# A change to a kernel

A Trainium2 kernel in raw Bass. Each change is traced through the code before it is run; then its result is given, and at the end why.

## The inputs

From the reference program:

~~~python
kernel_name = 'mk_sandwich_d1_jaxref_r8_5a9215'
_drawn_inputs = setup_inputs
def setup_inputs(seed: int=0):
    np.random.seed(seed)
    _w = jnp.asarray
    def _L0_attn_setup():
        import jax, jax.numpy as jnp
        import numpy as np
        NUM_HEADS = 16
        WINDOW_SIZE = 32
        key = jax.random.key(seed)
        ks = jax.random.split(key, 5)
        B, S, H = (2, 256, 128)
        scale = 0.02
        return {'x': jax.random.normal(ks[0], (B, S, H), dtype=jnp.float32), 'Wq': jax.random.normal(ks[1], (H, H), dtype=jnp.float32) * scale, 'bq': jnp.zeros((H,), dtype=jnp.float32), 'Wk': jax.random.normal(ks[2], (H, H), dtype=jnp.float32) * scale, 'bk': jnp.zeros((H,), dtype=jnp.float32), 'Wv': jax.random.normal(ks[3], (H, H), dtype=jnp.float32) * scale, 'bv': jnp.zeros((H,), dtype=jnp.float32), 'Wo': jax.random.normal(ks[4], (H, H), dtype=jnp.float32) * scale, 'bo': jnp.zeros((H,), dtype=jnp.float32)}
    _L0_attn_in = _L0_attn_setup()
    def _L0_ffn_setup():
        import jax, jax.numpy as jnp
        import numpy as np
        B, S, H = (2, 256, 128)
        I = 64
        E_R, E_Z = (32, 8)
        E_T = E_R + E_Z
        K = 6
        SCALE = 2.5
        W_INIT = 0.02
        key = jax.random.key(seed)
        k0, k1, k2, k3 = jax.random.split(key, 4)
        return {'hidden_states': jax.random.normal(k0, (B, S, H), jnp.float32), 'classifier_weight': jax.random.normal(k1, (E_T, H), jnp.float32) * W_INIT, 'e_score_correction_bias': jnp.zeros((E_T,), jnp.float32), 'gate_up_proj': jax.random.normal(k2, (E_T, 2 * I, H), jnp.float32) * W_INIT, 'down_proj': jax.random.normal(k3, (E_R, H, I), jnp.float32) * W_INIT}
    _L0_ffn_in = _L0_ffn_setup()
    _d = {'L0_attn_x': _L0_attn_in['x'], 'L0_attn_Wq': _L0_attn_in['Wq'], 'L0_attn_bq': _L0_attn_in['bq'], 'L0_attn_Wk': _L0_attn_in['Wk'], 'L0_attn_bk': _L0_attn_in['bk'], 'L0_attn_Wv': _L0_attn_in['Wv'], 'L0_attn_bv': _L0_attn_in['bv'], 'L0_attn_Wo': _L0_attn_in['Wo'], 'L0_attn_bo': _L0_attn_in['bo'], 'L0_ffn_classifier_weight': _L0_ffn_in['classifier_weight'], 'L0_ffn_e_score_correction_bias': _L0_ffn_in['e_score_correction_bias'], 'L0_ffn_gate_up_proj': _L0_ffn_in['gate_up_proj'], 'L0_ffn_down_proj': _L0_ffn_in['down_proj']}
    _x0 = _d['L0_attn_x']
    _d['L0_attn_x'] = jax.random.normal(jax.random.fold_in(jax.random.key(seed), 1), (4, 512, 128), dtype=_x0.dtype)
    del _x0
    return _d
def setup_inputs(seed=0):
    import zlib
    import numpy as np
    out = dict(_drawn_inputs(seed))
    spreads = {'L0_attn_bq': (0.0, 0.8),
     'L0_attn_bk': (0.0, 0.8),
     'L0_attn_bv': (0.0, 0.1),
     'L0_attn_bo': (0.0, 0.1),
     'L0_ffn_e_score_correction_bias': (0.0, 0.1)}
    factors = {'L0_attn_Wq': 8.0,
     'L0_attn_Wk': 8.0,
     'L0_ffn_classifier_weight': 8.0,
     'L0_ffn_gate_up_proj': 8.0,
     'L0_ffn_down_proj': 8.0}
    for name, (base, spread) in spreads.items():
        noise = np.random.default_rng([zlib.crc32(name.encode()), seed]).standard_normal(out[name].shape)
        drawn = base * np.exp(spread * noise) if base else spread * noise
        out[name] = jnp.asarray(drawn.astype(out[name].dtype))
    for name, factor in factors.items():
        out[name] = (out[name] * factor).astype(out[name].dtype)
    return out
~~~

## The kernel

This version passes the check below. Parts that the changes do not touch are left out, as marked.

~~~python
from contextlib import ExitStack
import numpy as np
import concourse.bass as bass
from concourse import mybir
from concourse.alu_op_type import AluOpType as ALU
ACT = mybir.ActivationFunctionType
F32 = mybir.dt.float32
F32R = mybir.dt.float32r
F16 = mybir.dt.float16
BF16 = mybir.dt.bfloat16
AX_X = mybir.AxisListType.X
P = 128
HEADS, HD = 16, 8
HG = 4
HPG = HEADS // HG
HALF_W = 16
QB = 32
KW = QB + 2 * HALF_W
NEG = -1e30
EPS = 1e-5
EXPERTS, ROUTED, TOPK = 40, 32, 6
# ... lines 22 to 24 left out
TAKEN, SENTINEL = 3e38, -3e38
def shape_constants(S):
    nb = S // QB
    ident = np.eye(P, dtype=np.float32)
    p = np.arange(P)
    own_head = ((p[:, None] // HD) % HPG == np.arange(HPG)).astype(np.float32)
    table = np.concatenate([ident, own_head], axis=1)
    q = p % QB
    band = np.zeros((P, nb, KW), np.float32)
    for b in range(nb):
        query, key = b * QB + q[:, None], b * QB - HALF_W + np.arange(KW)[None, :]
# ... lines 36 to 42 left out
    return table, band.reshape(P, nb * KW), selector.reshape(P, PAIRS * P)
def build_block(nc, x, Wq, bq, Wk, bk, Wv, bv, Wo, bo, cls_w, cls_bias, w_gu, w_down, table, band, selector, out):
    NSEQ, S, _ = x.shape
    TILES = S // P
    NB = S // QB
    NC = NB + 1
    PAD = HALF_W
    SK = S + 2 * PAD
    HC = HD + 1
    GW = HPG * HC
    PARTS = 3
    HALF = NB // 2
    HT = TILES // 2
    STAGES = [(hf, gp) for hf in range(2) for gp in range(HG // 2)]
    NSTAGE = len(STAGES)
# ... lines 58 to 63 left out
    POOL_SETS, DVE_SETS = 10, 3
    scale = 1.0 / float(np.sqrt(HD))
    with ExitStack() as ctx:
        def sb(name, shape, dt=F32):
            return ctx.enter_context(nc.sbuf_tensor(name, shape, dt))
# ... lines 69 to 73 left out
        score_ps = ctx.enter_context(nc.psum_tensor("score_ps", [P, 2, 512], F32))
        work_a, work_b = bank("work_a"), bank("work_b")
        score_flat = score_ps[:].rearrange("p a c -> p (a c)")
        turn_ps = (gate_ps, up_ps, route_ps, y_ps)
        table_sb = sb("table_sb", [P, P + HPG])
        ident, own_head = table_sb[:, 0:P], table_sb[:, P:P + HPG]
        ident_bf = sb("ident_bf", [P, P], BF16)
        select = sb("select", [P, PAIRS * P], F32R)
        band_bf = sb("band_bf", [P, NB * KW], BF16)
        minus_half, minus_one, eps_sb = (sb(n, [P, TILES]) for n in ("minus_half", "minus_one", "eps_sb"))
        wq_sb, wk_sb, wv_sb, wo_sb = (sb(n, [P, P]) for n in ("wq_sb", "wk_sb", "wv_sb", "wo_sb"))
        bq_sb, bk_sb, bv_sb = (sb(n, [P, 1]) for n in ("bq_sb", "bk_sb", "bv_sb"))
        bv_wide, bo_wide, out_bias = (sb(n, [P, P]) for n in ("bv_wide", "bo_wide", "out_bias"))
        cls_sb, cls_t = sb("cls_sb", [EXPERTS, P]), sb("cls_t", [P, EXPERTS])
# ... lines 88 to 94 stand in the diff
        x_stats, a_stats, y_stats = (sb(n, [P, TILES, 6]) for n in ("x_stats", "a_stats", "y_stats"))
        x_moments, a_moments, y_moments = (sb(n, [P, TILES, 2]) for n in ("x_moments", "a_moments", "y_moments"))
# ... lines 97 to 103 stand in the diff
        qk_parts = sb("qk_parts", [PARTS * QB, 2, HG, SK], F16)
        PART_PAIRS = (slice(1, 3), slice(1, 4, 2), slice(0, 3, 2))
        q_own = sb("q_own", [PARTS * QB, HG, NB, HPG, QB], F16)
# ... lines 107 to 117 stand in the diff
        r_shift, r_exp, r_score, r_scaled, r_weight = (
            sb(n, [P, TILES, EXPERTS]) for n in ("r_shift", "r_exp", "r_score", "r_scaled", "r_weight"))
        r_biased, r_marked = (sb(n, [P, TILES, EXPERTS + 2]) for n in ("r_biased", "r_marked"))
        top8 = sb("top8", [P, TILES, 8])
        route_hl = sb("route_hl", [P, TILES, P], F32R)
        route_t = sb("route_t", [P, S], F32R)
        pair_sb = sb("pair_sb", [P, 3, 2, S])
# ... lines 125 to 140 left out
        dve_consts = sem("dve_consts")
# ... lines 142 to 144 left out
        x_moments_ready, x_rstd_ready, xn_ready, xn_turned, xn_t_ready, q_done, k_done, v_done = map(sem, (
            "x_moments_ready", "x_rstd_ready", "xn_ready", "xn_turned", "xn_t_ready", "q_done", "k_done", "v_done"))
        q_hi_ready, k_hi_ready, q_lo_ready, k_lo_ready, qk_parts_in, q_own_ready = map(sem, (
            "q_hi_ready", "k_hi_ready", "q_lo_ready", "k_lo_ready", "qk_parts_in", "q_own_ready"))
        v_rows_ready, v_own_in, scores_done, shifted_ready, probs_ready, probs_t_ready = map(sem, (
            "v_rows_ready", "v_own_in", "scores_done", "shifted_ready", "probs_ready", "probs_t_ready"))
        pv_done, heads_ready, heads_turned, heads_t_ready, attn_done = map(sem, (
            "pv_done", "heads_ready", "heads_turned", "heads_t_ready", "attn_done"))
        attn_var_ready, x1_var_ready, attn_rstd_ready, x1_rstd_ready, x2_ready = map(sem, (
            "attn_var_ready", "x1_var_ready", "attn_rstd_ready", "x1_rstd_ready", "x2_ready"))
        x2_turned, x2_t_ready, x2_hi_ready, x2_lo_ready = map(sem, (
            "x2_turned", "x2_t_ready", "x2_hi_ready", "x2_lo_ready"))
        logits_done, r_shift_ready, r_exp_ready, zero_w_ready, route_ready, route_turned, route_t_ready = map(sem, (
            "logits_done", "r_shift_ready", "r_exp_ready", "zero_w_ready", "route_ready", "route_turned",
# ... lines 159 to 162 left out
        y_t_ready, y_turned, y_moments_ready, y_rstd_ready, ffn_n_ready = map(sem, (
            "y_t_ready", "y_turned", "y_moments_ready", "y_rstd_ready", "ffn_n_ready"))
        def turn_target(n, gu, down):
            if n < GU_TURNS:
                return gu[:, 2 * n:2 * n + 2].rearrange("p a s m -> p (a s m)")
            n -= GU_TURNS
            return down[:, 4 * n:4 * n + 4].rearrange("p a m -> p (a m)")
        def at_least(eng, signal, count):
            if not (isinstance(count, int) and count <= 0):
                eng.wait_ge(signal, count)
        SLOTS = [*LATE, *EARLY]
        TURN_FROM = -4
        def pair_of(slot, late, early):
            return (late, slot + PAIRS) if slot < 0 else (early, slot)
        def run_steps(eng, step):
            step(0, None, None, None)
            step(1, 0, None, 0)
            with eng.Fori(2, NSEQ) as a:
                step(a, a - 1, a - 2, a - 1)
            step(None, NSEQ - 1, NSEQ - 2, NSEQ - 1)
            step(None, None, NSEQ - 1, None)
        block = ctx.enter_context(nc.Block())
        @block.sync
        def _(sp):
            def load_x(a):
                at_least(sp, xn_ready, TILES * a)
                sp.dma_start(x_sb[:], x[bass.ds(a, 1)].rearrange("a (j p) h -> p (a j) h", p=P)).then_inc(x_in, 16)
            def part_queries_keys(a):
                sp.wait_ge(q_lo_ready, a + 1)
                sp.wait_ge(k_lo_ready, a + 1)
                for part, pair in enumerate(PART_PAIRS):
                    for g in range(HG):
                        rows = slice(QB * g, QB * (g + 1))
                        sp.dma_start(qk_parts[QB * part:QB * (part + 1), :, g, :],
                                     qk_split[rows, pair, :]).then_inc(qk_parts_in, 16)
            def spread_values(a):
                sp.wait_ge(v_rows_ready, 2 * (a + 1))
                for c in range(4):
                    rows, n = slice(QB * c, QB * (c + 1)), len(range(c, NC, 4))
                    for h in range(HPG):
                        sp.dma_start(v_own[QB * h:QB * (h + 1), c:NC:4, h, :],
# ... lines 204 to 210 stand in the diff
            sp.dma_start(table_sb[:], table).then_inc(table_in, 16)
            for dst, src in ((wq_sb, Wq), (wk_sb, Wk)):
                sp.dma_start(dst[:], src).then_inc(front_in, 16)
            gu = w_gu[0:ROUTED].rearrange("(p e) (s i) h -> e i p s h", e=2, s=2)
            down = w_down.rearrange("e h i -> h e i")
            for half in range(2):
                pairs = slice(HP * half, HP * (half + 1))
                for e in range(2):
                    for s in range(2):
                        sp.dma_start(gu_rows[half][INNER * e:INNER * (e + 1), :, s, :],
                                     gu[e, :, pairs, s, :]).then_inc(gu_in, 16)
# ... lines 222 to 234 stand in the diff
            sets = [(minus_half[:], -0.5), (minus_one[:], -1.0), (eps_sb[:], EPS), (xn_t[:, 0:PAD], 0.0),
                    (xn_t[:, PAD + S:], 0.0), (qk_split[:, 0:2, S:], 0.0), (qk_split[:, 2:4, 0:PAD], 0.0),
                    (qk_split[:, 2:4, PAD + S:], 0.0), (r_biased[:], SENTINEL),
                    (route_hl[:, :, 2 * ROUTED:].bitcast(F32), 0.0)]
            assert len(sets) == POOL_SETS
            for dst, value in sets:
# ... lines 241 to 256 left out
            def attention_deviations(b):
                pool.wait_ge(attn_var_ready, b + 1)
                pool.tensor_tensor(a_rstd[:], a_var[:], minus_half[:], ALU.pow).then_inc(attn_rstd_ready, 1)
            def second_deviations(b):
                pool.wait_ge(x1_var_ready, b + 1)
# ... lines 262 to 268 left out
            def zero_experts(b):
                pool.wait_ge(zero_w_ready, b + 1)
                at_least(pool, kept_in, 16 * b)
                ordered(pool.tensor_tensor(zero_part, x2[:],
                                           zero_w[:].unsqueeze(2).broadcast_to([P, TILES, P]), ALU.mult))
            def hidden_low(e, p):
                n = e * PAIRS + p
                pool.wait_ge(h_hi_ready, n + 1)
                at_least(pool, down_done, n + 1 - HB)
                pool.tensor_tensor(h_lo[:, p % HB, :], hidden[:, p % 2, :], h_hi[:, p % HB, :].bitcast(F32),
                                   ALU.subtract).then_inc(h_lo_ready, 1)
            def tail_deviations(e):
                pool.wait_ge(y_moments_ready, e + 1)
                inverse_deviation(y_moments, y_var, y_neg, y_rstd, y_shift).then_inc(y_rstd_ready, 1)
# ... lines 283 to 290 left out
            def step(a, b, late, early):
                steps[0] = 0
                pool.sem_clear(pool_step)
                for slot in SLOTS:
                    e, p = pair_of(slot - 1, late, early)
                    if e is not None:
                        hidden_low(e, p)
                    if a is not None:
                        if slot == -8:
# ... lines 300 to 317 stand in the diff
                    keep()
            run_steps(pool, step)
            pool.wait_ge(out_done, 16 * NSEQ)
        @block.scalar
        def _(act):
            for dst, src in ((wv_sb, Wv), (bq_sb, bq.rearrange("(p a) -> p a", a=1)),
# ... lines 324 to 328 left out
            def turned_high(n):
                if 0 <= n < TURNS:
                    act.wait_ge(turned, n + 1)
                    act.activation(turn_target(n, gu_hi, down_hi), turn_ps[n % 4][:], ACT.Copy).then_inc(turned_hi, 1)
            def normalise(dst, src, r, sh, signal):
                for j in range(TILES):
                    act.activation(dst[:, j, :], src(j), ACT.Identity, bias=sh[:, j:j + 1],
                                   scale=r[:, j:j + 1]).then_inc(signal, 1)
            def first_norm(a):
                act.wait_ge(x_rstd_ready, a + 1)
                normalise(xn, lambda j: x_sb[:, j, :], x_rstd, x_shift, xn_ready)
            def take_xn(a):
                act.wait_ge(xn_turned, a + 1)
                if isinstance(a, int):
                    act.wait_ge(pool_consts, POOL_SETS)
                act.activation(xn_t[:, PAD:PAD + S], work_a[:], ACT.Copy).then_inc(xn_t_ready, 1)
            def queries(a):
                act.wait_ge(q_done, a + 1)
                act.activation(q_hi, work_b[:], ACT.Identity, bias=bq_sb[:, 0:1])
                act.activation(q_f[:], work_b[:], ACT.Identity, bias=bq_sb[:, 0:1]).then_inc(q_hi_ready, 1)
            def keys(a):
                act.wait_ge(k_done, a + 1)
                act.activation(k_hi, work_a[:], ACT.Identity, bias=bk_sb[:, 0:1])
                act.activation(k_f[:], work_a[:], ACT.Identity, bias=bk_sb[:, 0:1]).then_inc(k_hi_ready, 1)
            def values(a):
                act.wait_ge(v_done, a + 1)
                act.activation(v_rows[:, 0:TILES, :, 0:HD],
                               score_ps[:, 0, :].rearrange("p (j h d) -> p j h d", h=HEADS, d=HD),
                               ACT.Copy).then_inc(v_rows_ready, 1)
                act.activation(v_rows[0:QB, TILES, :, 0:HD],
                               score_ps[0:QB, 1, 0:P].rearrange("p (h d) -> p h d", d=HD),
                               ACT.Copy).then_inc(v_rows_ready, 1)
# ... lines 361 to 367 stand in the diff
            def take_x2(b):
                act.wait_ge(x2_turned, b + 1)
                act.activation(x2_t[:], score_ps[:, 0, :], ACT.Copy).then_inc(x2_t_ready, 1)
            def route_exp(b):
                act.wait_ge(r_shift_ready, b + 1)
                act.activation(r_exp[:], r_shift[:], ACT.Exp).then_inc(r_exp_ready, 1)
            def high_x2(b):
                act.wait_ge(x2_t_ready, b + 1)
                at_least(act, up_done, b * PAIRS)
                act.activation(x2_hi[:], x2_t[:], ACT.Copy).then_inc(x2_hi_ready, 1)
            def take_route(b):
                act.wait_ge(route_turned, b + 1)
                at_least(act, route_wide, b * PAIRS)
                act.activation(route_t[:], score_ps[:, 0, :], ACT.Copy).then_inc(route_t_ready, 1)
            def silu(e, p):
                n = e * PAIRS + p
                act.wait_ge(gate_done, n + 1)
                at_least(act, gated_ready, n - 1)
                act.activation(silu_sb[:, p % 2, :], gate_ps[:], ACT.Silu).then_inc(silu_ready, 1)
            def hidden_high(e, p):
                n = e * PAIRS + p
                act.wait_ge(hidden_ready, n + 1)
                at_least(act, down_done, n + 1 - HB)
                act.activation(h_hi[:, p % HB, :], hidden[:, p % 2, :], ACT.Copy).then_inc(h_hi_ready, 1)
            def take_y(e, a):
                act.wait_ge(down_done, (e + 1) * PAIRS)
                if a is not None:
                    act.wait_ge(k_lo_ready, a + 1)
                act.activation(y_t[:], y_ps[:], ACT.Copy).then_inc(y_t_ready, 1)
            def tail_norm(e):
                act.wait_ge(y_rstd_ready, e + 1)
# ... lines 399 to 419 stand in the diff
                            take_route(b)
                    if a is not None:
                        if slot == -7:
                            first_norm(a)
                        if slot == -6:
# ... lines 425 to 442 stand in the diff
        @block.vector
        def _(dve):
            steps = [0]
            def ordered(ins):
                steps[0] += 1
                ins.then_inc(dve_step, 1)
                dve.wait_ge(dve_step, steps[0])
            def turned_low(n):
                if 0 <= n < TURNS:
                    dve.wait_ge(turned_hi, n + 1)
                    dve.tensor_tensor(turn_target(n, gu_lo, down_lo), turn_ps[n % 4][:],
                                      turn_target(n, gu_hi, down_hi).bitcast(F32),
                                      ALU.subtract).then_inc(turned_lo, 1)
            def statistics(st, m, tile):
                for j in range(TILES):
                    last = dve.bn_stats(st[:, j, :], tile(j))
                ordered(last)
                for j in range(TILES):
                    last = dve.bn_aggr(m[:, j, :], st[:, j, :])
                return last
            def with_eps(v, m):
                return dve.tensor_scalar(v[:], m[:, :, 1], EPS, None, ALU.add)
            def normalise(dst, src, m):
                for j in range(TILES):
                    last = dve.tensor_scalar(dst[:, j, :], src[:, j, :], m[:, j, 0:1], a_rstd[:, j:j + 1],
                                             ALU.subtract, ALU.mult)
                return last
            def first_statistics(a):
                dve.wait_ge(x_in, 16 * (a + 1))
                statistics(x_stats, x_moments, lambda j: x_sb[:, j, :]).then_inc(x_moments_ready, 1)
            def own_queries(a, heads):
                dve.wait_ge(qk_parts_in, 16 * PARTS * HG * (a + 1))
                for h in heads:
                    dve.tensor_scalar(q_own[:, :, :, h, :],
# ... lines 477 to 489 stand in the diff
            def turn_probs(s, u):
# ... lines 491 to 506 stand in the diff
                with_eps(a_var, a_moments).then_inc(attn_var_ready, 1)
            def add_attention(b):
                dve.wait_ge(attn_rstd_ready, b + 1)
                ordered(normalise(attn, attn, a_moments))
                dve.wait_ge(x_again_in, 16 * (b + 1))
                at_least(dve, kept_in, 16 * b)
                ordered(dve.tensor_tensor(x1, x_again[:], attn[:], ALU.add))
                ordered(statistics(a_stats, a_moments, lambda j: x1[:, j, :]))
                with_eps(a_var, a_moments).then_inc(x1_var_ready, 1)
# ... lines 516 to 520 left out
            def route_shift(s):
# ... lines 522 to 524 left out
                dve.tensor_tensor(r_shift[:], logits, wide(r_max), ALU.subtract).then_inc(r_shift_ready, 1)
# ... lines 526 to 533 left out
            def choose(s):
                for j in range(TILES):
                    last = dve.max(top8[:, j, :], r_biased[:, j, 0:EXPERTS])
                ordered(last)
                ordered(dve.memset(top8[:, :, TOPK:8], SENTINEL))
                for j in range(TILES):
                    last = dve.match_replace(r_marked[:, j, :], top8[:, j, :], r_biased[:, j, :], TAKEN)
                ordered(last)
# ... lines 542 to 555 left out
            def weigh(e, p):
# ... lines 557 to 559 left out
                at_least(dve, h_lo_ready, n - 1)
                dve.tensor_tensor(hidden[:, p % 2, :], gated[:, p % 2, :], route_ps[:],
                                  ALU.mult).then_inc(hidden_ready, 1)
            def tail_statistics(e):
                dve.wait_ge(y_turned, e + 1)
                dve.wait_ge(kept_in, 16 * (e + 1))
                at_least(dve, out_done, 16 * e)
                ordered(dve.tensor_tensor(ffn, work_b[:].rearrange("p (j h) -> p j h", j=TILES),
                                          kept[:, 1], ALU.add))
                statistics(y_stats, y_moments, lambda j: ffn[:, j, :]).then_inc(y_moments_ready, 1)
            def step(a, b, late, early):
                steps[0] = 0
                dve.sem_clear(dve_step)
                for slot in SLOTS:
                    e, p = pair_of(slot - 1, late, early)
                    if e is not None:
                        weigh(e, p)
# ... lines 577 to 598 stand in the diff
                        if slot == -2:
                            route_scores(b)
                        if slot == -1:
                            choose(b)
# ... lines 603 to 630 stand in the diff
            def output_bias():
                dve.wait_ge(setup_pe, 1)
                dve.tensor_tensor(out_bias[:], score_ps[:, 0, 0:P], bo_wide[:], ALU.add).then_inc(setup_done, 1)
                dve.tensor_copy(cls_t[:], score_ps[:, 1, 0:EXPERTS]).then_inc(setup_done, 1)
# ... lines 635 to 641 stand in the diff
            def turn_weights(n):
                if not 0 <= n < TURNS:
                    return
                at_least(pe, turned_hi, n - 3)
                at_least(pe, turned_lo, n - 3)
                if n < GU_TURNS:
                    if n % (GU_TURNS // 2) == 0:
                        pe.wait_ge(gu_in, 128)
                    half, first = divmod(2 * n, HP)
                    tiles = [gu_rows[half][:, first + i // 2, i % 2, :] for i in range(4)]
                else:
                    pe.wait_ge(down_in, 32)
                    half, first = divmod(4 * (n - GU_TURNS), HP)
                    tiles = [down_rows[half][:, first + i, :] for i in range(4)]
                for i, t in enumerate(tiles):
                    last = pe.transpose(turn_ps[n % 4][:, P * i:P * (i + 1)], t, ident)
                last.then_inc(turned, 1)
            def turn_tiles(ps, src):
                for j in range(TILES):
                    last = pe.transpose(ps[:, P * j:P * (j + 1)], src[:, j, :], ident)
                return last
            def turn_xn(a):
                pe.wait_ge(xn_ready, TILES * (a + 1))
                at_least(pe, heads_ready, 2 * a)
# ... lines 666 to 676 stand in the diff
                                     wv_sb[:].rearrange("i (g h d) -> i h g d", g=HG, h=HPG), start=True, stop=True)
                last.then_inc(v_done, 1)
            def scores(a, u):
                hf, gp = STAGES[u]
                if u == 0:
                    pe.wait_ge(q_own_ready, HPG * (a + 1))
                    pe.wait_ge(qk_parts_in, 16 * PARTS * HG * (a + 1))
                    pe.wait_ge(v_rows_ready, 2 * (a + 1))
                    at_least(pe, route_t_ready, a)
                else:
                    pe.wait_ge(shifted_ready, a * NSTAGE + u)
                for i in range(2):
                    pe.matmul(score_ps[:, i, :], ident_bf[:], band_bf[:, hf * 512:(hf + 1) * 512],
                              start=True, stop=False, skip_group_check=True)
                for b in range(HALF):
                    at = QB * (hf * HALF + b)
                    for i in range(2):
                        last = pe.matmul(score_ps[:, i, KW * b:KW * (b + 1)],
                                         q_own[:, 2 * gp + i, hf * HALF + b].rearrange("p h q -> p (h q)"),
                                         qk_parts[:, 1, 2 * gp + i, at:at + KW], start=False, stop=True,
                                         skip_group_check=True)
                last.then_inc(scores_done, 1)
            def mix_values(s, hf):
                pe.wait_ge(probs_t_ready, s * NSTAGE + 2 * (hf + 1))
# ... lines 701 to 714 stand in the diff
                last.then_inc(pv_done, 1)
            def turn_heads(b):
                pe.wait_ge(heads_ready, 2 * (b + 1))
                pe.wait_ge(shifted_ready, NSTAGE * (b + 1))
                turn_tiles(score_ps[:, 0, :], heads_out).then_inc(heads_turned, 1)
            def project_heads(b):
                pe.wait_ge(heads_t_ready, b + 1)
                for j in range(TILES):
# ... lines 723 to 732 stand in the diff
                for j in range(TILES):
# ... lines 734 to 741 stand in the diff
            def three_products(ps, w_hi, w_lo, a_hi, a_lo, start, stop):
                pe.matmul(ps, w_hi, a_hi, start=start, stop=False)
                pe.matmul(ps, w_lo, a_hi, start=False, stop=False)
                return pe.matmul(ps, w_hi, a_lo, start=False, stop=stop)
            def gate_and_up(e, p):
                n = e * PAIRS + p
# ... lines 748 to 750 left out
                at_least(pe, silu_ready, n)
                three_products(gate_ps[:], gu_hi[:, p, 0, :], gu_lo[:, p, 0, :], x2_hi[:], x2_lo[:],
                               True, True).then_inc(gate_done, 1)
                at_least(pe, gated_ready, n)
                three_products(up_ps[:], gu_hi[:, p, 1, :], gu_lo[:, p, 1, :], x2_hi[:], x2_lo[:],
                               True, True).then_inc(up_done, 1)
            def spread_route(e, p):
# ... lines 758 to 760 left out
                at_least(pe, hidden_ready, n)
                pe.matmul(route_ps[:], select[:, P * p:P * (p + 1)], route_t[:], start=True,
                          stop=True).then_inc(route_wide, 1)
            def expert_down(e, p):
# ... lines 765 to 767 left out
                if p == 0:
                    at_least(pe, y_t_ready, e)
                three_products(y_ps[:], down_hi[:, p, :], down_lo[:, p, :], h_hi[:, p % HB, :], h_lo[:, p % HB, :],
                               p == 0, p == PAIRS - 1).then_inc(down_done, 1)
            def turn_y(e):
                pe.wait_ge(y_t_ready, e + 1)
                for j in range(TILES):
                    last = pe.transpose(work_b[:, P * j:P * (j + 1)], y_t[:, P * j:P * (j + 1)], ident)
                last.then_inc(y_turned, 1)
            def setup():
                pe.wait_ge(back_in, 16 * BACK)
                pe.wait_ge(bias_wide, 1)
                pe.wait_ge(shifted_ready, NSTAGE)
                pe.matmul(score_ps[:, 0, 0:P], bv_wide[:], wo_sb[:], start=True, stop=True)
                pe.transpose(score_ps[:, 1, 0:EXPERTS], cls_sb[:], ident[0:EXPERTS, 0:EXPERTS]).then_inc(setup_pe, 1)
            def step(a, b, late, early):
                for slot in SLOTS:
# ... lines 785 to 822 stand in the diff
                        spread_route(e, p)
            pe.wait_ge(table_in, 16)
# ... lines 825 to 831 stand in the diff
        "L0_ffn_gate_up_proj", "L0_ffn_down_proj"]
def kernel(**inputs):
    import concourse.bacc as bacc
    from concourse.bass_utils import run_bass_kernel_spmd
    nc = bacc.Bacc("TRN2", target_bir_lowering=False, num_devices=1)
    arrays = {f"in_{name}": np.ascontiguousarray(inputs[name]) for name in _INS}
# ... lines 838 to 845 left out
~~~

## The check

Each version is built for the chip and then run in the instruction-level simulator with its race detector on. The run must end, and the outputs must be finite and agree with the reference within bounds. A version can fail by a data race, a semaphore race, a deadlock, NaN or inf, wrong values, a read of memory that it has not written, or a refusal by the build. The simulator fills memory that was never written with NaN and refuses most reads of bytes that still belong to an earlier tile. The race detector takes semaphore waits and drains, with what follows from them, as order. Queue order serves between TensorE's matmuls and transposes, except in the row-tile case below; on another engine it does not order a compute instruction's write after an earlier compute instruction's read, whatever the distance. It also counts as data races, when nothing orders them, two engines on one PSUM bank and 32-partition quadrant, reads included; two matmuls from different row tiles of one tiling mode into one bank and quadrant; and two Pool instructions in which different Q7 cores both read or both write the same 16 partitions, the cores being counted from each operand's start partition. A wait on an engine's compute instruction covers its earlier compute instructions. Most reads of SBUF or PSUM bytes last written under another tensor's name are refused, padding included.

## Change 1, to the kernel above

~~~diff
--- before.py
+++ after.py
@@ -88,7 +88,7 @@
         cls_bias_sb = sb("cls_bias_sb", [P, EXPERTS])
         gu_hi, gu_lo = (sb(n, [P, PAIRS, 2, P], F32R) for n in ("gu_hi", "gu_lo"))
         down_hi, down_lo = (sb(n, [P, PAIRS, P], F32R) for n in ("down_hi", "down_lo"))
-        x_sb, x_again = (sb(n, [P, TILES, P]) for n in ("x_sb", "x_again"))
+        x_sb = sb("x_sb", [P, TILES, P])
         carry_kept = sb("carry_kept", [P, 2, 2, TILES, P])
         carry, kept = carry_kept[:, 0], carry_kept[:, 1]
         x1, zero_part = carry[:, 0], carry[:, 1]
@@ -97,7 +97,8 @@
         x_var, x_neg, x_rstd, x_shift, a_var, a_rstd, y_var, y_neg, y_rstd, y_shift = (
             sb(n, [P, TILES]) for n in ("x_var", "x_neg", "x_rstd", "x_shift", "a_var", "a_rstd", "y_var", "y_neg",
                                         "y_rstd", "y_shift"))
-        xn, xn_t = sb("xn", [P, TILES, P]), sb("xn_t", [P, SK])
+        attn, xn_t = sb("attn", [P, TILES, P]), sb("xn_t", [P, SK])
+        xn = attn
         q_f, k_f = sb("q_f", [P, S]), sb("k_f", [P, S])
         qk_split = sb("qk_split", [P, 4, SK], F16)
         q_lo, q_hi, k_hi, k_lo = (qk_split[:, i, 0:S] if i < 2 else qk_split[:, i, PAD:PAD + S] for i in range(4))
@@ -107,11 +108,11 @@
         v_rows = sb("v_rows", [P, TILES + 1, HEADS, HC])
         v_own = sb("v_own", [P, NC, HPG, HG * HC])
         row_max = sb("row_max", [P, 2, HALF])
-        probs = sb("probs", [P, 3, 2 * HALF * KW])
+        probs = sb("probs", [P, NSTAGE, 2 * HALF * KW])
         probs_t = sb("probs_t", [P, 2, HG, HALF * KW])
         denom_inv = sb("denom_inv", [P, 2, HT * HEADS])
         heads_out, heads_t = sb("heads_out", [P, TILES, P]), sb("heads_t", [P, S])
-        attn = sb("attn", [P, TILES, P])
+        x_again = heads_out
         x2, x2_t = sb("x2", [P, TILES, P]), heads_t
         x2_hi, x2_lo = sb("x2_hi", [P, S], F32R), sb("x2_lo", [P, S], F32R)
         r_max, r_sum, r_inv, zero_w = (sb(n, [P, TILES]) for n in ("r_max", "r_sum", "r_inv", "zero_w"))
@@ -204,7 +205,7 @@
                                      v_rows[rows, 0:n, HG * h:HG * (h + 1), :].rearrange("k n g d -> k n (g d)")
                                      ).then_inc(v_own_in, 16)
             def load_x_again(a):
-                at_least(sp, x1_var_ready, a)
+                sp.wait_ge(heads_turned, a + 1)
                 sp.dma_start(x_again[:],
                              x[bass.ds(a, 1)].rearrange("a (j p) h -> p (a j) h", p=P)).then_inc(x_again_in, 16)
             load_x(0)
@@ -222,13 +223,14 @@
                 sp.dma_start(down_rows[half].rearrange("h p (e i) -> h (p e) i", e=2),
                              down[:, 2 * HP * half:2 * HP * (half + 1), :]).then_inc(down_in, 16)
             part_queries_keys(0)
+            sp.wait_ge(dve_consts, DVE_SETS)
             spread_values(0)
-            load_x_again(0)
             with sp.Fori(1, NSEQ) as a:
                 load_x(a)
+                load_x_again(a - 1)
                 part_queries_keys(a)
                 spread_values(a)
-                load_x_again(a)
+            load_x_again(NSEQ - 1)
         @block.gpsimd
         def _(pool):
             pool.dma_start(band_bf[:], band).then_inc(cast_in, 16)
@@ -300,18 +302,17 @@
                             first_deviations(a)
                         if slot == -4:
                             low_queries(a)
-                        if slot == -3:
                             low_keys(a)
                     if b is not None:
+                        if slot == -7:
+                            attention_deviations(b)
                         if slot == -6:
-                            attention_deviations(b)
-                        if slot == -5:
                             second_deviations(b)
                         if slot == 0:
                             zero_experts(b)
+                    if late is not None and slot == 5:
+                        tail_deviations(late)
                     if late is not None and slot == 6:
-                        tail_deviations(late)
-                    if late is not None and slot == 7:
                         tail_residual(late)
                         store(late)
                 if b is not None:
@@ -361,7 +362,7 @@
             def exponentials(s, u):
                 n = s * NSTAGE + u
                 act.wait_ge(shifted_ready, n + 1)
-                act.activation(probs[:, u % 3, :], probs[:, u % 3, :], ACT.Exp, scale=scale).then_inc(probs_ready, 1)
+                act.activation(probs[:, u, :], probs[:, u, :], ACT.Exp, scale=scale).then_inc(probs_ready, 1)
             def take_heads(b):
                 act.wait_ge(heads_turned, b + 1)
                 act.activation(heads_t[:], score_ps[:, 0, :], ACT.Copy).then_inc(heads_t_ready, 1)
@@ -399,21 +400,19 @@
                 normalise(ffn_n, lambda j: ffn[:, j, :], y_rstd, y_shift, ffn_n_ready)
             def step(a, b, late, early):
                 for slot in SLOTS:
+                    if b is not None and slot == -7:
+                        take_heads(b)
                     e, p = pair_of(slot, late, early)
-                    if b is not None and slot == -3:
-                        take_x2(b)
                     if e is not None:
                         silu(e, p)
-                    if b is not None and slot == -1:
+                    if b is not None and slot == (-1 if late is not None else -3):
                         high_x2(b)
                     e, p = pair_of(slot - 1, late, early)
                     if e is not None:
                         hidden_high(e, p)
-                    if late is None and early is None and b is None:
-                        turned_high(slot - TURN_FROM)
                     if b is not None:
-                        if slot == -7:
-                            take_heads(b)
+                        if slot == -4:
+                            take_x2(b)
                         if slot == -2:
                             route_exp(b)
                         if slot == 0:
@@ -425,18 +424,20 @@
                             take_xn(a)
                         if slot == -5:
                             queries(a)
-                        if slot == -4:
                             keys(a)
+                        if slot == -2:
                             values(a)
                         if slot == 3:
                             exponentials(a, 0)
                             exponentials(a, 1)
-                        if slot == 6:
+                        if slot == 5:
                             exponentials(a, 2)
                             exponentials(a, 3)
+                    if a is not None and b is None:
+                        turned_high(slot - TURN_FROM)
                     if late is not None and slot == 2:
                         take_y(late, a)
-                    if late is not None and slot == 7:
+                    if late is not None and slot == 6:
                         tail_norm(late)
             act.wait_ge(front_in, 16 * FRONT)
             run_steps(act, step)
@@ -477,13 +478,13 @@
                                       qk_parts[:, 0, :, 0:S].rearrange("p g (b q) -> p g b q", q=QB),
                                       own_head[0:PARTS * QB, h:h + 1], None, ALU.mult).then_inc(q_own_ready, 1)
             def blocks_of(t, u):
-                return t[:, u % 3, :].rearrange("p (g b k) -> p g b k", g=2, b=HALF)
+                return t[:, u, :].rearrange("p (g b k) -> p g b k", g=2, b=HALF)
             def shift_scores(s, u):
                 n = s * NSTAGE + u
                 dve.wait_ge(scores_done, n + 1)
                 found = score_ps[:].rearrange("p g (b k) -> p g b k", b=HALF)
                 ordered(dve.tensor_reduce(row_max[:], found, AX_X, ALU.max))
-                at_least(dve, probs_t_ready, n - 2 if u == 3 else s * NSTAGE)
+                at_least(dve, probs_t_ready, n - NSTAGE + 1)
                 dve.tensor_tensor(blocks_of(probs, u), found,
                                   row_max[:].unsqueeze(3).broadcast_to([P, 2, HALF, KW]),
                                   ALU.subtract).then_inc(shifted_ready, 1)
@@ -491,16 +492,18 @@
                 hf, gp = STAGES[u]
                 dve.wait_ge(probs_ready, s * NSTAGE + u + 1)
                 dve.transpose(probs_t[:, hf, 2 * gp:2 * gp + 2, :],
-                              probs[:, u % 3, :].rearrange("p (g c) -> p g c", g=2)).then_inc(probs_t_ready, 1)
+                              probs[:, u, :].rearrange("p (g c) -> p g c", g=2)).then_inc(probs_t_ready, 1)
             def divide_heads(s, hf):
                 dve.wait_ge(pv_done, 2 * s + hf + 1)
-                sums = work_a[:, 0:HT * HEADS * HC].rearrange("p (a c) -> p a c", c=HC)
+                sums = (work_a, work_b)[hf][:, 0:HT * HEADS * HC].rearrange("p (a c) -> p a c", c=HC)
                 ordered(dve.reciprocal(denom_inv[:, hf, :], sums[:, :, HD]))
                 dve.tensor_tensor(heads_out[:, HT * hf:HT * (hf + 1), :].rearrange("p j (a d) -> p (j a) d", d=HD),
                                   sums[:, :, 0:HD], denom_inv[:, hf, :].unsqueeze(2).broadcast_to([P, HT * HEADS, HD]),
                                   ALU.mult).then_inc(heads_ready, 1)
-            def attention_statistics(b):
+            def attention_statistics(b, a):
                 dve.wait_ge(attn_done, b + 1)
+                if a is not None:
+                    dve.wait_ge(xn_turned, a + 1)
                 ordered(dve.tensor_tensor(attn[:], score_ps[:, 1, :].rearrange("p (j h) -> p j h", j=TILES),
                                           out_bias[:].unsqueeze(1).broadcast_to([P, TILES, P]), ALU.add))
                 ordered(statistics(a_stats, a_moments, lambda j: attn[:, j, :]))
@@ -577,22 +580,17 @@
                     e, p = pair_of(slot, late, early)
                     if e is not None:
                         gate_up(e, p)
-                    if a is not None and b is None:
-                        turned_low(slot - TURN_FROM)
-                        if slot == -5:
-                            widen_bias()
-                        if slot == 7:
-                            output_bias()
                     if b is not None:
-                        if slot == -1:
+                        if slot == (-1 if late is not None else -3):
                             low_x2(b)
                         if slot == -8:
+                            divide_heads(b, 0)
                             divide_heads(b, 1)
+                        if slot == -7:
+                            attention_statistics(b, a)
                         if slot == -6:
-                            attention_statistics(b)
+                            add_attention(b)
                         if slot == -5:
-                            add_attention(b)
-                        if slot == -4:
                             second_norm(b)
                         if slot == -3:
                             route_shift(b)
@@ -603,28 +601,26 @@
                     if a is not None:
                         if slot == -8:
                             first_statistics(a)
-                        if slot == -1:
-                            own_queries(a, (0, 1))
                         if slot == 0:
-                            own_queries(a, (2, 3))
-                        if slot == 1:
-                            shift_scores(a, 0)
-                        if slot == 2:
-                            shift_scores(a, 1)
-                        if slot == 3:
-                            shift_scores(a, 2)
-                        if slot == 4:
+                            own_queries(a, range(HPG))
+                        if 1 <= slot <= 4:
+                            shift_scores(a, slot - 1)
+                        if slot == 6:
                             turn_probs(a, 0)
                             turn_probs(a, 1)
-                        if slot == 5:
-                            shift_scores(a, 3)
-                        if slot == 6:
-                            divide_heads(a, 0)
-                    if late is not None and slot == 6:
+                        if slot == 7:
+                            turn_probs(a, 2)
+                            turn_probs(a, 3)
+                    if a is not None and b is None:
+                        turned_low(slot - TURN_FROM)
+                        if slot == -8:
+                            dve.memset(v_own[:], 0.0).then_inc(dve_consts, 1)
+                        if slot == -5:
+                            widen_bias()
+                        if slot == 7:
+                            output_bias()
+                    if late is not None and slot == 5:
                         tail_statistics(late)
-                    if a is not None and slot == 7:
-                        turn_probs(a, 2)
-                        turn_probs(a, 3)
             def widen_bias():
                 dve.wait_ge(back_in, 16 * BACK)
                 dve.tensor_copy(bv_wide[:], bv_sb[:, 0:1].broadcast_to([P, P])).then_inc(bias_wide, 1)
@@ -635,7 +631,6 @@
             dve.memset(v_rows[:], 1.0).then_inc(dve_consts, 1)
             dve.wait_ge(table_in, 16)
             dve.tensor_copy(ident_bf[:], ident).then_inc(dve_consts, 1)
-            dve.memset(v_own[:], 0.0).then_inc(dve_consts, 1)
             run_steps(dve, step)
         @block.tensor
         def _(pe):
@@ -666,11 +661,10 @@
                 turn_tiles(work_a[:], xn).then_inc(xn_turned, 1)
             def queries_keys(a):
                 pe.wait_ge(xn_t_ready, a + 1)
-                at_least(pe, y_moments_ready, a - 2)
                 pe.matmul(work_b[:], wq_sb[:], xn_t[:, PAD:PAD + S], start=True, stop=True).then_inc(q_done, 1)
                 pe.matmul(work_a[:], wk_sb[:], xn_t[:, PAD:PAD + S], start=True, stop=True).then_inc(k_done, 1)
             def values(a):
-                at_least(pe, attn_var_ready, a)
+                at_least(pe, r_shift_ready, a)
                 for j in range(TILES + 1):
                     keys = min(P, SK - P * j)
                     last = pe.matmul(score_flat[0:keys, P * j:P * (j + 1)], xn_t[:, P * j:P * j + keys],
@@ -701,14 +695,14 @@
                 if hf == 0:
                     pe.wait_ge(v_own_in, 16 * 4 * HPG * (s + 1))
                 else:
-                    pe.wait_ge(heads_ready, 2 * s + 1)
+                    at_least(pe, y_moments_ready, s - 1)
                 for j in range(HT):
                     for g in range(HG):
                         col = (j * HG + g) * GW
                         for side in range(2):
                             for r in range(4):
                                 b = 4 * j + r
-                                last = pe.matmul(work_a[QB * r:QB * (r + 1), col:col + GW],
+                                last = pe.matmul((work_a, work_b)[hf][QB * r:QB * (r + 1), col:col + GW],
                                                  probs_t[:, hf, g, b * KW + side * QB:b * KW + (side + 1) * QB],
                                                  v_own[:, hf * HALF + b + side, :, HC * g:HC * (g + 1)],
                                                  start=(side == 0), stop=(side == 1), skip_group_check=True)
@@ -723,10 +717,8 @@
                     last = pe.matmul(score_ps[:, 1, P * j:P * (j + 1)], heads_t[:, P * j:P * (j + 1)], wo_sb[:],
                                      start=True, stop=True)
                 last.then_inc(attn_done, 1)
-            def turn_x2(b, a):
+            def turn_x2(b):
                 pe.wait_ge(x2_ready, b + 1)
-                if a is not None:
-                    pe.wait_ge(v_rows_ready, 2 * (a + 1))
                 turn_tiles(score_ps[:, 0, :], x2).then_inc(x2_turned, 1)
             def logits(b):
                 pe.wait_ge(x2_t_ready, b + 1)
@@ -734,8 +726,10 @@
                     last = pe.matmul(score_ps[:, 1, EXPERTS * j:EXPERTS * (j + 1)], x2_t[:, P * j:P * (j + 1)],
                                      cls_t[:], start=True, stop=True)
                 last.then_inc(logits_done, 1)
-            def turn_route(b):
+            def turn_route(b, a):
                 pe.wait_ge(route_ready, b + 1)
+                if a is not None:
+                    pe.wait_ge(v_rows_ready, 2 * (a + 1))
                 for j in range(TILES):
                     last = pe.transpose(score_ps[:, 0, P * j:P * (j + 1)], route_hl[:, j, :].bitcast(F32), ident)
                 last.then_inc(route_turned, 1)
@@ -785,38 +779,37 @@
                     e, p = pair_of(slot - LAG, late, early)
                     if e is not None:
                         expert_down(e, p)
-                    if b is not None and slot == -3:
-                        turn_x2(b, a)
+                    if b is not None and slot == -7:
+                        turn_heads(b)
                     e, p = pair_of(slot, late, early)
                     if e is not None:
                         gate_and_up(e, p)
-                    if a is not None and b is None:
-                        turn_weights(slot - TURN_FROM)
-                        if slot == 7:
-                            setup()
                     if b is not None:
                         if slot == -8:
                             mix_values(b, 1)
                         if slot == -7:
-                            turn_heads(b)
-                        if slot == -6:
                             project_heads(b)
+                        if slot == -4:
+                            turn_x2(b)
                         if slot == -3:
                             logits(b)
                         if slot == 0:
-                            turn_route(b)
+                            turn_route(b, a)
                     if a is not None:
                         if slot == -6:
                             turn_xn(a)
                         if slot == -5:
                             queries_keys(a)
-                        if slot == -4:
+                        if slot == -2:
                             values(a)
-                        if 1 <= slot <= 3:
+                        if 1 <= slot <= 4:
                             scores(a, slot - 1)
-                        if slot == 5:
+                        if slot == 7:
                             mix_values(a, 0)
-                            scores(a, 3)
+                    if a is not None and b is None:
+                        turn_weights(slot - TURN_FROM)
+                        if slot == 7:
+                            setup()
                     if late is not None and slot == 3:
                         turn_y(late)
                     if e is not None:
@@ -825,7 +818,7 @@
             pe.wait_ge(front_in, 16 * FRONT)
             pe.wait_ge(cast_in, 32)
             pe.wait_ge(pool_consts, POOL_SETS)
-            pe.wait_ge(dve_consts, DVE_SETS)
+            pe.wait_ge(dve_consts, DVE_SETS - 1)
             run_steps(pe, step)
 _INS = ["L0_attn_x", "L0_attn_Wq", "L0_attn_bq", "L0_attn_Wk", "L0_attn_bk", "L0_attn_Wv", "L0_attn_bv",
         "L0_attn_Wo", "L0_attn_bo", "L0_ffn_classifier_weight", "L0_ffn_e_score_correction_bias",
~~~

### Trace

**1. Hunks in order.**
- `x_again` loses its buffer and becomes `heads_out`. `xn` becomes an alias of `attn`. `probs` grows from 3 to `NSTAGE` = 4 slots.
- SP: `load_x_again` waits `heads_turned`, runs one step later, and `dve_consts` is awaited before `spread_values(0)`.
- Pool: `low_keys`, both deviations and the tail work each move a slot earlier.
- ACT: `take_heads`, `take_x2`, `high_x2`, `keys`, `values`, exponentials, `turned_high` and `tail_norm` move.
- DVE: probs indexed by `u`, new `probs_t_ready` count, `divide_heads` half 1 reads `work_b`, `attention_statistics(b, a)` waits `xn_turned`, order changes, `v_own` memset moves.
- PE: waits altered in `queries_keys`, `values`, `mix_values`, `turn_x2` and `turn_route`; slots move; `dve_consts` count is 2.

**2. Space.** TILES = 4, so `x_again` and one of `xn`/`attn` free 2048 B each per partition. One probs slot is 2*8*64*4 = 4096 B. Net change: 0 bytes.

**3. Does the `x_again` DMA clobber `heads_out`?** `divide_heads(b,0/1)` writes, `turn_heads(b)` reads and increments `heads_turned`, and SP waits b+1 before its DMA. `add_attention(b)` waits `x_again_in` 16(b+1), and its add is `ordered`, so the read is complete before the next `divide_heads` on DVE writes. SP loop: a=1 loads 0, a=2 loads 1, a=3 loads 2, and the tail call loads 3. Each has a matching count.

**4. `xn`/`attn` in one buffer.** `first_norm(a)` writes at slot -7 and `turn_xn(a)` reads at PE slot -6. DVE waits `xn_turned` a+1 before writing attention rows. In reverse, `first_norm(a+1)` waits `x_rstd_ready`, which goes back through Pool to `x_moments_ready` from `first_statistics(a+1)`, issued after the ordered add that read `attn`. With a=None, `attn_done` follows the last `turn_xn` on PE.

**5. Does that new wait form a cycle?** DVE at slot -7 blocks until PE slot -6. Middle trip, late pairs:
- PE slot -7: `turn_heads`, gate/up 9, `project_heads`, `spread_route(9)`. The last needs the hidden of pair 8, which DVE weighs first in slot -7.
- PE slot -6: gate/up 10 needs silu 9 (ACT -7, before `first_norm`) and gated 9 (DVE -7, before the statistics).
- `expert_down(slot-LAG)`: LAG is not printed. In the passing code, LAG 2 would make PE slot 2 wait on `y_t_ready` while ACT is held at `silu` of slot 2, which PE had not produced; LAG 1 would meet the same wait at slot 1. So LAG is at least 3, and slot -6 needs at most pair 7, weighed at slot -8.
- `turn_xn` needs `heads_ready` 2a, given at DVE slot -8. SP's `load_x(a)` precedes `load_x_again(a-1)`.

No cycle.

**6. Attention chain.** DVE -7 statistics, Pool -7, DVE -6 add, Pool -6, DVE -5 norm, PE -4 `turn_x2`, ACT -4 `take_x2`, PE -3 logits, DVE -3 `route_shift`, PE -2 `values`. Each producer stands in an earlier or the same slot, with no reversed wait before it. `high_x2` and `low_x2` at -3 occur only in step(1,0,None,0), after `take_x2` at -4; `up_done` count is 0 there.

**7. `score_ps` banks.** `turn_x2` overwrites bank 0 after `project_heads` waited `heads_t_ready`. `values(a)` now follows logits: bank 0 was released by `x2_t_ready`, and bank 1 by `r_shift_ready` ≥ a = b+1. Some route lines are left out; the printed reader of `logits` is the subtract that carries that increment. `turn_route` waits `v_rows_ready` 2(a+1), covering both ACT reads. `scores` u=0 waits `route_t_ready` and `v_rows_ready`. No pair of engines is left loose on a bank.

**8. `work_b` gained a user.** Could `mix_values(b,1)` hit `tail_statistics`? The preceding step had late = b-2; its read is complete at `y_moments_ready` b-1, exactly `s - 1`. Values: b=0 gives -1, skipped; b=1 gives 0; b=2 gives 1; b=3 gives 2. `queries_keys(a)` lost its own wait, but `a-2` equals b-1, already waited by PE at slot -8. Its write after `divide_heads(b,1)` is covered by `heads_ready` 2a in `turn_xn`. ACT's reads in `queries` precede `k_lo_ready`, which `take_y` waits for before `turn_y`. In the final step `turn_y(3)` comes after the gated pairs issued behind `tail_statistics(2)`.

**9. `work_a`.** Half 0 is written at PE slot 7 and divided at next slot -8, while half 1 goes to another bank. The removed `heads_ready` 2s+1 guarded the shared bank, no longer needed. `turn_xn` waits both halves. `denom_inv` reuse is ordered through `turn_xn`'s wait and the next `pv_done`.

**10. Probs.** `shift_scores(s,u)` overwrites slot u, last read by turn number (s-1)*4+u, so the needed count is n-3 = `n - NSTAGE + 1`. n=4 needs 1; n=15 needs 12. Exponentials 0,1 at ACT slot 3 need shifts from DVE 1 and 2; 2,3 at slot 5 need DVE 3 and 4. Scores 3 at PE slot 4 needs shift 2 at DVE 3. `turn_probs` at 6 and 7 feeds `mix_values` 0 at slot 7 and 1 at -8. `probs_t` was released by `pv_done` waited in `divide_heads`.

**11. `v_own` and `v_rows`.** The memset runs in step 0 only, slot -8, making `dve_consts` 3; SP waits 3 before writing. PE's count 2 is reached by the v_rows memset and `ident_bf` copy, both earlier in the one DVE FIFO; the third cannot stand in for them. Later spreads follow `v_done`, after `mix_values(b,1)` on PE. Overwriting `v_rows` at -2 follows the `v_own_in` wait in `mix_values(b,0)`.

**12. Step 0 weight turns.** n = slot+4, and PE needs turned counts n-3. At slot 3, n=7 needs 4, completed at slot -1. ACT's turn 7 comes after exp 1, whose shift is at DVE slot 2. PE slot 7: mix (probs_t 2 from DVE 6), turn 11 (count 8), then setup needing shifted 4. `output_bias` follows `turn_probs` 3 and waits only `setup_pe`. No cycle. `output_bias`' PSUM reads precede the `heads_ready` 2 that `turn_heads(0)` waits for.

**13. Early and tail work.** `heads_t` shares `x2_t`: `take_x2` waits PE's `x2_turned`, after projection. Tail: PE `turn_y` 3, DVE 5, Pool 5, ACT 6, Pool 6; `keep()` stays at the end. Pool's `low_keys` beside `low_queries` targets another plane of `qk_split`. All four q_own increments come at DVE slot 0, before scores at 1.

**14. Weighing.** No fault survives. The riskiest access is attention writing into the `xn` buffer; `dve.wait_ge(xn_turned, a + 1)` closes it, and the slot order of step 5 lets that wait be met. Residual risk lies in the left-out waits. Forecast: a pass.

Verdict before the run: it passes the check (chance of passing: 88 in 100).

### Result

The version passed the check.

## Why change 1 passed

A near version failed with a data race:

~~~text
RaceCondition: Single-core race (core 0)
WRITE(v_own) without proper synchronization with prior op WRITE(v_own) which is DVE instruction #11, but this WRITE is only synchronized with DVE instructions through #10. The current op is SDMA packets on HWDGE queue of SP (qSPDynamicHW) engines 0,1,2,3,4,5,6,7,8,9,10,11,12,13,14,15 (#26 on engine 0).
Prior Instruction I-1015 : DVE Memset out=[dt.float32@v_own_set:[[2448, 128], [1, 2448]]] mode=Const constant=0  update:S[dve_consts]++1
[cut]
~~~

From that version to this one:

~~~diff
--- before.py
+++ after.py
@@ -173,5 +173,5 @@
                 eng.wait_ge(signal, count)
         SLOTS = [*LATE, *EARLY]
-        TURN_FROM = -3
+        TURN_FROM = -4
         def pair_of(slot, late, early):
             return (late, slot + PAIRS) if slot < 0 else (early, slot)
@@ -224,4 +224,5 @@
                              down[:, 2 * HP * half:2 * HP * (half + 1), :]).then_inc(down_in, 16)
             part_queries_keys(0)
+            sp.wait_ge(dve_consts, DVE_SETS)
             spread_values(0)
             with sp.Fori(1, NSEQ) as a:
@@ -690,10 +691,10 @@
                                          skip_group_check=True)
                 last.then_inc(scores_done, 1)
-            def mix_values(s, hf, tail):
+            def mix_values(s, hf):
                 pe.wait_ge(probs_t_ready, s * NSTAGE + 2 * (hf + 1))
                 if hf == 0:
                     pe.wait_ge(v_own_in, 16 * 4 * HPG * (s + 1))
-                if tail is not None:
-                    pe.wait_ge(y_moments_ready, tail + 1)
+                else:
+                    at_least(pe, y_moments_ready, s - 1)
                 for j in range(HT):
                     for g in range(HG):
@@ -786,5 +787,5 @@
                     if b is not None:
                         if slot == -8:
-                            mix_values(b, 1, late)
+                            mix_values(b, 1)
                         if slot == -7:
                             project_heads(b)
@@ -805,5 +806,5 @@
                             scores(a, slot - 1)
                         if slot == 7:
-                            mix_values(a, 0, None)
+                            mix_values(a, 0)
                     if a is not None and b is None:
                         turn_weights(slot - TURN_FROM)
~~~

The easiest place to break is the zeroing of `v_own`. The change moves `dve.memset(v_own[:], 0.0)` from before `run_steps` into step 0, slot -8, behind `first_statistics(0)`, and lowers PE's wait to `DVE_SETS - 1`. `spread_values(0)` otherwise waits only for `v_rows_ready`. That signal leads back through ACT, PE and Pool to `x_moments_ready`, which covers DVE instructions up to the last `bn_aggr`.

In the near version, the `v_rows` memset, the `ident_bf` copy, four `bn_stats` and four `bn_aggr` make ten instructions, so the `v_own` memset is #11. The message says exactly this: the DMA write is "only synchronized with DVE instructions through #10", and it names the Memset of `v_own_set`. The passing version adds `sp.wait_ge(dve_consts, DVE_SETS)` before `spread_values(0)`. The third increment is carried by that memset, so the DMA cannot start before the zeros have landed.

In the kernel before the change, the memset stood ahead of `first_statistics`, and PE waited for all `DVE_SETS` before any product. On a chip, a late memset could wipe spread values (not run).

The trace in hindsight. The forecast was right. Step 11 decided it: it put the memset in step 0 only, counted `dve_consts` to 3 and named SP's wait of 3 before the write, which is the wait whose absence the near run reports. Step 14 ranked the `attn`/`xn` sharing as riskiest; the wait it quotes does close that access. The lower bound on `LAG` in step 5 was derived from printed waits, since its value is left out, and step 7 leaned partly on left-out route lines; the pass settles both doubts for the simulator.

To carry over. When an initialising memset moves behind an instruction whose signal starts the chain to a later DMA into the same buffer, recount which of that engine's instructions the chain covers, and look for a wait on the memset's own increment.
